# A change to a kernel

A Trainium2 kernel in raw Bass. Each change is traced through the code before it is run; then its result is given, and at the end why.

## The kernel

This version passes the check below.

~~~python
import numpy as np
import concourse.bass as bass
from concourse import mybir
from contextlib import ExitStack
def preln_attention_ffn(nc: bass.Bass, x_d, wqkv_d, bv_d, wout_d, bout_d, relk_d, relv_d, alphas_d,
                        wffn_d, bffn_d, lorab_d, out_d):
    f32, bf16 = mybir.dt.float32, mybir.dt.bfloat16
    ALU, ACT = mybir.AluOpType, mybir.ActivationFunctionType
    AX = mybir.AxisListType
    B, N, DIM = x_d.shape
    P = 128
    DH = relv_d.shape[1]
    VOCAB = relv_d.shape[0]
    MAXREL = (VOCAB - 1) // 2
    NP = wqkv_d.shape[0]
    H = 2 * NP
    ORDER = alphas_d.shape[1] // H
    TOPK = 32
    ROUNDS = TOPK // 8
    SCALE = DH ** -0.5
    E_ = 8
    R_ = lorab_d.shape[0] // E_
    SCALING = 16 / R_
    EPS = 1e-5
    T = N // P
    TILES = B * T
    HEADS = B * H
    BODY = 4
    ITS = HEADS // BODY
    LOW = -3.0e38
    WIN = 192
    EXT = 2 * P + MAXREL - 1
    EDGE0, EDGE1 = MAXREL - 1, P - 1
    FFN = DIM + E_ + R_
    LATE = P + 2 * ORDER
    xT_d = nc.dram_tensor("xT_scratch", (P, B * N), f32).ap()
    cols_d = nc.dram_tensor("cols_scratch", (P, NP * 4), f32).ap()
    late_d = nc.dram_tensor("late_scratch", (NP, LATE), f32).ap()
    band_d = [nc.dram_tensor(f"band_scratch{i}", (P, T * EXT), f32).ap() for i in range(BODY)]
    diag_d = [nc.dram_tensor(f"diag_scratch{i}", (P, T * 2 * P), f32).ap() for i in range(BODY)]
    ctx = ExitStack()
    with ctx:
        def sb(name, shape, dt=f32):
            return ctx.enter_context(nc.sbuf_tensor(name, shape, dt))
        def sem(name):
            return ctx.enter_context(nc.semaphore(name))
        ident = sb("ident", [P, P])
        ones = sb("ones", [P, WIN])
        left = sb("left", [P, MAXREL + WIN])
        relk = sb("relk", [P, VOCAB])
        relv = sb("relv", [P, 2, DH])
        relv0 = sb("relv0", [P, DH])
        colt = sb("colt", [P, NP, 4])
        bqk = sb("bqk", [P, NP, 2])
        late_sb = sb("late_sb", [1, NP, LATE])
        bv_sb = sb("bv_sb", [1, NP * P])
        al_sb = sb("al_sb", [1, NP * 2 * ORDER])
        zeros = sb("zeros", [P, 2 * P * T])
        x_sb = sb("x_sb", [P, TILES, DIM])
        stats = sb("stats", [P, TILES, 6])
        mv = sb("mv", [P, TILES, 2])
        std = sb("std", [P, TILES])
        rstd = sb("rstd", [P, TILES])
        xn = sb("xn", [P, TILES, DIM])
        xnT = sb("xnT", [P, B * N])
        w_sb = [sb(f"w_sb{i}", [P, 3 * P]) for i in range(2)]
        xT = [sb(f"xT{i}", [P, N]) for i in range(2)]
        cols = [sb(f"cols{i}", [P, 4]) for i in range(2)]
        late = [sb(f"late{i}", [P, LATE]) for i in range(2)]
        q_sb = [sb(f"q_sb{i}", [P, N]) for i in range(2)]
        k_sb = [sb(f"k_sb{i}", [P, T, N]) for i in range(2)]
        v_sb = [sb(f"v_sb{i}", [P, T, P]) for i in range(2)]
        band = [sb(f"band{i}", [P, T * EXT]) for i in range(BODY)]
        skew = [sb(f"skew{i}", [P, T, N]) for i in range(BODY)]
        s_sb = [sb(f"s_sb{i}", [P, T, N]) for i in range(BODY)]
        top8 = [sb(f"top8_{i}", [P, T, ROUNDS * 8]) for i in range(2)]
        work = [sb(f"work{t}", [P, 2, N]) for t in range(T)]
        nmax = [sb(f"nmax{i}", [P, T]) for i in range(2)]
        rsum = [sb(f"rsum{i}", [P, T]) for i in range(2)]
        rinv = [sb(f"rinv{i}", [P, T]) for i in range(2)]
        e_sb = [sb(f"e_sb{i}", [P, T, N]) for i in range(2)]
        a_sb = [sb(f"a_sb{i}", [P, T, N]) for i in range(BODY)]
        aT = [sb(f"aT{i}", [P, T, N]) for i in range(2)]
        lefts = [sb(f"lefts{i}", [P, MAXREL + WIN]) for i in range(2)]
        diag = [sb(f"diag{i}", [P, T, P + 1]) for i in range(BODY)]
        diagT = [sb(f"diagT{i}", [P, N]) for i in range(2)]
        v1 = sb("v1", [P, T, 2, DH])
        v2 = sb("v2", [P, T, 2, DH])
        u1 = sb("u1", [P, T, DH])
        u2 = [sb(f"u2_{i}", [P, T, DH]) for i in range(2)]
        u3 = [sb(f"u3_{i}", [P, T, DH]) for i in range(2)]
        u23 = sb("u23", [P, T, DH])
        res = sb("res", [P, HEADS, T, DH])
        wout = sb("wout", [P, NP, DIM])
        bout = sb("bout", [P, DIM])
        wffn = sb("wffn", [P, FFN])
        bffn = sb("bffn", [P, DIM + E_])
        lorab = sb("lorab", [E_ * R_, DIM])
        rcur = [sb(f"rcur{t}", [P, H, DH]) for t in range(T)]
        rT = [sb(f"rT{t}", [P, NP, P]) for t in range(T)]
        y_sb = x_sb
        agg = [sb(f"agg{t}", [P, 2]) for t in range(T)]
        yn = [sb(f"yn{t}", [P, DIM]) for t in range(T)]
        ynT = [sb(f"ynT{t}", [P, P]) for t in range(T)]
        base = [sb(f"base{t}", [P, FFN]) for t in range(T)]
        lmax = [sb(f"lmax{t}", [P, 1]) for t in range(T)]
        gate = [sb(f"gate{t}", [P, E_]) for t in range(T)]
        gsum = [sb(f"gsum{t}", [P, 2]) for t in range(T)]
        gbf = [sb(f"gbf{t}", [P, E_], bf16) for t in range(T)]
        z_sb = [sb(f"z_sb{t}", [P, P]) for t in range(T)]
        zT = [sb(f"zT{t}", [E_ * R_, P]) for t in range(T)]
        o_sb = [sb(f"o_sb{t}", [P, DIM]) for t in range(T)]
        def pb(name):
            return ctx.enter_context(nc.psum_tensor(name, [P, 512], f32))
        ps_s, ps_t, ps_g, ps_qk, ps_p, ps_v = (pb(n) for n in ("ps_s", "ps_t", "ps_g", "ps_qk", "ps_p", "ps_v"))
        ps_r = ctx.enter_context(nc.psum_tensor("ps_r", [P, T, 512], f32))
        ps_x, ps_e, ps_f = [ps_s, ps_qk], [ps_t, ps_g], [ps_p, ps_v]
        ps_y = [ps_r[:, t, 0:DIM] for t in range(T)]
        consts_in = sem("consts_in")
        x_in = sem("x_in")
        made = sem("made")
        scratch_zero = sem("scratch_zero")
        tables = sem("tables")
        alpha_exp = sem("alpha_exp")
        tables_out = sem("tables_out")
        dve_p = sem("dve_p")
        std_done = sem("std_done")
        xn_done = sem("xn_done")
        xnT_ready = sem("xnT_ready")
        xnT_saved = sem("xnT_saved")
        xT_out = sem("xT_out")
        pair_in = [sem("pair_in0"), sem("pair_in1")]
        late_in = [sem("late_in0"), sem("late_in1")]
        qk_ready, qk_saved = sem("qk_ready"), sem("qk_saved")
        v_ready, v_saved, v_biased = sem("v_ready"), sem("v_saved"), sem("v_biased")
        p_ready, band_saved = sem("p_ready"), sem("band_saved")
        band_out = [sem(f"band_out{i}") for i in range(BODY)]
        skew_in = [sem(f"skew_in{i}") for i in range(BODY)]
        s_ready, s_saved = sem("s_ready"), sem("s_saved")
        s_added = sem("s_added")
        top_step = sem("top_step")
        nmax_done, exp_done = sem("nmax_done"), sem("exp_done")
        masked, rinv_done = sem("masked"), sem("rinv_done")
        normed = sem("normed")
        diag_out = [sem(f"diag_out{i}") for i in range(BODY)]
        diag_in = [sem(f"diag_in{i}") for i in range(BODY)]
        t_ready, t_saved = sem("t_ready"), sem("t_saved")
        g_ready, g_saved = sem("g_ready"), sem("g_saved")
        left_done, left_summed = sem("left_done"), sem("left_summed")
        r1_ready, r2_ready, r3_ready = sem("r1_ready"), sem("r2_ready"), sem("r3_ready")
        r1_saved, r2_saved, r3_saved = sem("r1_saved"), sem("r2_saved"), sem("r3_saved")
        u_done = sem("u_done")
        summed = sem("summed")
        passed = sem("passed")
        xb_done = sem("xb_done")
        rcur_done = sem("rcur_done")
        rT_ready, rT_saved = sem("rT_ready"), sem("rT_saved")
        y_ready, y_done = sem("y_ready"), sem("y_done")
        y_stats = sem("y_stats")
        std2_done = sem("std2_done")
        yn_done, ynT_ready, ynT_saved = sem("yn_done"), sem("ynT_ready"), sem("ynT_saved")
        f_ready, f_saved = sem("f_ready"), sem("f_saved")
        lmax_done, gate_exp = sem("lmax_done"), sem("gate_exp")
        z_done, zT_ready, zT_saved = sem("z_done"), sem("zT_ready"), sem("zT_saved")
        l_ready, o_done = sem("l_ready"), sem("o_done")
        out_sent = [sem(f"out_sent{t}") for t in range(T)]
        block = ctx.enter_context(nc.Block())
        def sweep(eng, slot):
            for it in (-1, 0, 1):
                for s in range(BODY):
                    slot(it, s)
            with eng.Fori(2, ITS - 2) as it:
                for s in range(BODY):
                    slot(it, s)
            for it in (ITS - 2, ITS - 1, ITS):
                for s in range(BODY):
                    slot(it, s)
        def there(it, s):
            return not isinstance(it, int) or 0 <= BODY * it + s < HEADS
        def wait(eng, semaphore, each, it, s):
            if not isinstance(it, int) or BODY * it + s >= 0:
                eng.wait_ge(semaphore, it * (BODY * each) + (s + 1) * each)
        def wait_pair(eng, semaphore, each, it, s):
            if not isinstance(it, int) or BODY * it + s >= 0:
                eng.wait_ge(semaphore, it * (2 * each) + (s // 2 + 1) * each)
        def wait_dma(eng, ring, it, s):
            if not isinstance(it, int) or BODY * it + s >= 0:
                eng.wait_ge(ring[s % BODY], it * 16 + (s // BODY + 1) * 16)
        def wait_pair_dma(eng, ring, each, it, s):
            if not isinstance(it, int) or BODY * it + s >= 0:
                p = s // 2
                eng.wait_ge(ring[p % 2], it * each + (p // 2 + 1) * each)
        def batches(eng, body):
            body(0)
            with eng.Fori(1, B) as b:
                body(b)
        def reach(eng, semaphore, value):
            if not isinstance(value, int) or value > 0:
                eng.wait_ge(semaphore, value)
        def settle(eng):
            eng.sem_inc(passed)
        CONSTS = 13
        MADE = 7 + BODY
        @block.sync
        def _(sp):
            sp.dma_start(x_sb[:], x_d.rearrange("b (t p) d -> p (b t) d", p=P)).then_inc(x_in, 16)
            for dst, src in ((relk[0:DH, :], relk_d), (relk[DH:P, :], relk_d), (relv[:, 0, :], relv_d[0:P, :]), (relv[:, 1, :], relv_d[0:P, :]),
                             (relv0[:], relv_d[P:P + 1, :].to_broadcast([P, DH])),
                             (bqk[:], wqkv_d[:, :, 3 * P:3 * P + 2].rearrange("h p c -> p h c")),
                             (bv_sb[:], bv_d), (al_sb[:], alphas_d),
                             (wout[:], wout_d.rearrange("(h p) n -> p h n", p=P)),
                             (bout[:], bout_d.to_broadcast([P, DIM])), (wffn[:], wffn_d),
                             (bffn[:], bffn_d.to_broadcast([P, DIM + E_])), (lorab[:], lorab_d)):
                sp.dma_start(dst, src).then_inc(consts_in, 16)
            sp.wait_ge(made, MADE)
            for i in range(BODY):
                sp.dma_start(diag_d[i], zeros[:]).then_inc(scratch_zero, 16)
            sp.wait_ge(tables, 1)
            sp.dma_start(cols_d, colt[:].rearrange("p h c -> p (h c)")).then_inc(tables_out, 16)
            sp.dma_start(late_d.rearrange("h c -> (h c)").unsqueeze(0), late_sb[:].rearrange("p h c -> p (h c)")).then_inc(tables_out, 16)
            sp.wait_ge(xnT_saved, TILES // 4)
            sp.dma_start(xT_d, xnT[:]).then_inc(xT_out, 16)
            sp.wait_ge(xT_out, 16)
            sp.wait_ge(tables_out, 32)
            sp.wait_ge(scratch_zero, 16 * BODY)
            def load_pair(it, s):
                par = (s // 2) % 2
                pair = it * 2 + s // 2
                hp, b = pair % NP, pair // NP
                wait_pair(sp, v_ready, 1, it, s - 4)
                settle(sp)
                wait_pair(sp, qk_saved, 5, it, s - 4)
                settle(sp)
                sp.dma_start(w_sb[par][:], wqkv_d[bass.ds(hp, 1), :, 0:3 * P].rearrange("h p c -> p (h c)")
                             ).then_inc(pair_in[par], 16)
                sp.dma_start(cols[par][:], cols_d[:, bass.ds(hp * 4, 4)]).then_inc(pair_in[par], 16)
                sp.dma_start(xT[par][:], xT_d[:, bass.ds(b * N, N)]).then_inc(pair_in[par], 16)
            def load_late(it, s):
                par = (s // 2) % 2
                hp = (it * 2 + s // 2) % NP
                wait_pair(sp, v_biased, 1, it, s - 4)
                settle(sp)
                wait(sp, u_done, 1, it, s - 3)
                settle(sp)
                wait(sp, summed, 3, it, s - 3)
                settle(sp)
                sp.dma_start(late[par][:], late_d[bass.ds(hp, 1), :].to_broadcast([P, LATE])
                             ).then_inc(late_in[par], 16)
            load_pair(0, 0)
            def slot(it, s):
                if there(it, s - 1):
                    r = (s - 1) % BODY
                    wait(sp, normed, T, it, s - 1)
                    settle(sp)
                    wait_dma(sp, diag_in, it, s - 1 - BODY)
                    src = a_sb[r][:].rearrange("p t n -> p (t n)")
                    src = bass.AP(src.tensor, 0, [[T * N, P], [N + MAXREL, T], [1, WIN]])
                    dst = bass.AP(diag_d[r].tensor, MAXREL, [[T * 2 * P, P], [WIN, T], [1, WIN]])
                    sp.dma_start(dst, src).then_inc(diag_out[r], 16)
                if there(it, s + 2):
                    r = (s + 2) % BODY
                    wait_dma(sp, band_out, it, s + 2)
                    settle(sp)
                    wait(sp, s_added, 1, it, s + 2 - BODY)
                    src = bass.AP(band_d[r].tensor, P - 1, [[T * EXT - 1, P], [EXT, T], [1, WIN]])
                    dst = bass.AP(skew[r][:].tensor, 0, [[T * N, P], [N + MAXREL, T], [1, WIN]])
                    sp.dma_start(dst, src).then_inc(skew_in[r], 16)
                if s % 2 == 0 and there(it, s):
                    load_late(it, s)
                if s % 2 == 1 and there(it, s + 5):
                    load_pair(it, s + 5)
                if there(it, s - 1):
                    r = (s - 1) % BODY
                    wait_dma(sp, diag_out, it, s - 1)
                    settle(sp)
                    wait(sp, g_ready, 1, it, s - 1 - BODY)
                    src = bass.AP(diag_d[r].tensor, 1, [[T * 2 * P + 1, P], [2 * P, T], [1, P]])
                    sp.dma_start(diag[r][:, :, 1:P + 1], src).then_inc(diag_in[r], 16)
                if there(it, s + 3):
                    r = (s + 3) % BODY
                    wait(sp, band_saved, 5, it, s + 3)
                    settle(sp)
                    wait_dma(sp, skew_in, it, s + 3 - BODY)
                    sp.dma_start(band_d[r], band[r][:]).then_inc(band_out[r], 16)
            sweep(sp, slot)
            def send(b):
                for t in range(T):
                    reach(sp, o_done, b * T + (t + 1))
                    settle(sp)
                    sp.dma_start(out_d[bass.ds(b, 1), t * P:(t + 1) * P, :].rearrange("b p d -> p (b d)"),
                                 o_sb[t][:]).then_inc(out_sent[t], 16)
            batches(sp, send)
            for t in range(T):
                sp.wait_ge(out_sent[t], 16 * B)
        @block.gpsimd
        def _(pool):
            nc.gpsimd.memset(ones[:], 1.0).then_inc(made, 1)
            pool.wait_ge(made, 1)
            nc.gpsimd.affine_select(out=ident[:], in_=ones[:, 0:P], compare_op=ALU.is_equal, fill=0.0, base=0,
                                    pattern=[[-1, P]], channel_multiplier=1).then_inc(made, 1)
            for a, n, base in ((0, MAXREL, -MAXREL), (MAXREL, WIN, P - MAXREL)):
                nc.gpsimd.affine_select(out=left[:, a:a + n], in_=ones[:, 0:n], compare_op=ALU.is_ge, fill=0.0,
                                        base=base, pattern=[[-1, n]], channel_multiplier=1).then_inc(made, 1)
            nc.gpsimd.memset(v1[:], 0.0).then_inc(made, 1)
            nc.gpsimd.memset(v2[:], 0.0).then_inc(made, 1)
            for i in range(BODY):
                nc.gpsimd.memset(skew[i][:], 0.0).then_inc(made, 1)
            nc.gpsimd.memset(zeros[:], 0.0).then_inc(made, 1)
            pool.wait_ge(x_in, 16)
            pool.wait_ge(consts_in, 16 * CONSTS)
            pool.wait_ge(made, MADE)
            def slot(it, s):
                if there(it, s - 1):
                    r, par = (s - 1) % BODY, (s - 1) % 2
                    wait(pool, rinv_done, 1, it, s - 1)
                    settle(pool)
                    for t in range(T):
                        nc.gpsimd.tensor_scalar(a_sb[r][:, t, :], a_sb[r][:, t, :], rinv[par][:, t:t + 1], 1.0,
                                                ALU.mult, ALU.mult).then_inc(normed, 1)
                if there(it, s - 1):
                    r, par = (s - 1) % BODY, (s - 1) % 2
                    wait(pool, left_summed, T, it, s - 3)
                    wait(pool, normed, T, it, s - 1)
                    nc.gpsimd.tensor_tensor(lefts[par][:, 0:MAXREL], a_sb[r][:, 0, 0:MAXREL], left[:, 0:MAXREL],
                                            ALU.mult).then_inc(left_done, 1)
                    nc.gpsimd.tensor_tensor(lefts[par][:, MAXREL:MAXREL + WIN], a_sb[r][:, 1, 0:WIN],
                                            left[:, MAXREL:MAXREL + WIN], ALU.mult).then_inc(left_done, 1)
                if there(it, s + 1):
                    r = (s + 1) % BODY
                    wait_dma(pool, skew_in, it, s + 1)
                    wait(pool, s_saved, 1, it, s + 1)
                    nc.gpsimd.tensor_tensor(s_sb[r][:], s_sb[r][:], skew[r][:], ALU.add).then_inc(s_added, 1)
                if s % 2 == 1 and there(it, s - 1):
                    par = ((s - 1) // 2) % 2
                    wait_pair(pool, v_saved, 1, it, s - 1)
                    wait_pair_dma(pool, late_in, 16, it, s - 1)
                    nc.gpsimd.tensor_tensor(v_sb[par][:], v_sb[par][:],
                                            late[par][:, 0:P].unsqueeze(1).to_broadcast([P, T, P]),
                                            ALU.add).then_inc(v_biased, 1)
                if there(it, s - 3):
                    par = (s - 3) % 2
                    c = P + ((s - 3) % 2) * ORDER
                    alpha0 = late[((s - 3) // 2) % 2][:, c:c + 1]
                    wait_pair_dma(pool, late_in, 16, it, s - 3)
                    wait(pool, u_done, 1, it, s - 3)
                    settle(pool)
                    flat = "p t d -> p (t d)"
                    wait(pool, summed, 3, it, s - 4)
                    settle(pool)
                    nc.gpsimd.tensor_scalar(u1[:], v1[:, :, par, :], alpha0, 1.0,
                                            ALU.mult, ALU.mult).then_inc(summed, 1)
                    nc.gpsimd.tensor_tensor(u23[:], u2[par][:], u3[par][:], ALU.add).then_inc(summed, 1)
                    pool.wait_ge(summed, it * (3 * BODY) + (3 * (s - 3) + 2))
                    settle(pool)
                    nc.gpsimd.tensor_tensor(res[:, bass.ds(it * BODY + (s - 3), 1), :, :].rearrange("p k t d -> p (k t d)"),
                                            u1[:].rearrange(flat), u23[:].rearrange(flat), ALU.add).then_inc(summed, 1)
            sweep(pool, slot)
            pool.wait_ge(xn_done, TILES)
            nc.gpsimd.tensor_tensor(x_sb[:], x_sb[:], bout[:].unsqueeze(1).to_broadcast([P, TILES, DIM]),
                                    ALU.add).then_inc(xb_done, 1)
            pool.wait_ge(summed, 3 * HEADS)
            def gather(b):
                for t in range(T):
                    reach(pool, rT_ready, (b - 1) * (2 * T) + (2 * t + 2))
                    nc.gpsimd.tensor_copy(rcur[t][:], res[:, bass.ds(b * H, H), t, :]).then_inc(rcur_done, 1)
            batches(pool, gather)
        @block.scalar
        def _(act):
            act.wait_ge(consts_in, 16 * CONSTS)
            nc.scalar.activation(late_sb[:, :, P:LATE], al_sb[:].rearrange("p (h c) -> p h c", h=NP), ACT.Exp,
                                 scale=-1.0).then_inc(alpha_exp, 1)
            act.wait_ge(dve_p, 2 * TILES + 1)
            nc.scalar.activation(std[:], mv[:, :, 1], ACT.Sqrt).then_inc(std_done, 1)
            for g in range(TILES // 4):
                act.wait_ge(xnT_ready, g + 1)
                nc.scalar.copy(xnT[:, g * 4 * P:(g + 1) * 4 * P], ps_x[g % 2][:]).then_inc(xnT_saved, 1)
            def slot(it, s):
                def alpha(j):
                    c = P + (s % 2) * ORDER + j
                    return late[((s - 2) // 2) % 2][:, c:c + 1]
                flat = "p t d -> p (t d)"
                def save_k(par, t, ranges):
                    for a, n, col in ranges:
                        nc.scalar.activation(k_sb[par][:, t, a:a + n], ps_qk[:, N + a:N + a + n], ACT.Identity,
                                             bias=cols[par][:, col:col + 1], scale=SCALE).then_inc(qk_saved, 1)
                def save(ready, dst, col, t, saved):
                    act.wait_ge(ready, it * (T * BODY) + (T * (s - 2) + t + 1))
                    o = col + (s % 2) * DH
                    nc.scalar.copy(dst[:, t, s % 2, :], ps_r[:, t, o:o + DH]).then_inc(saved, 1)
                def exponent(t):
                    par = s % 2
                    wait(act, nmax_done, 1, it, s)
                    wait(act, masked, T, it, s - 2)
                    nc.scalar.activation(e_sb[par][:, t, :], s_sb[s % BODY][:, t, :], ACT.Exp,
                                         bias=nmax[par][:, t:t + 1], scale=1.0).then_inc(exp_done, 1)
                if there(it, s + 3):
                    r = (s + 3) % BODY
                    wait(act, p_ready, 1, it, s + 3)
                    wait_dma(act, band_out, it, s + 3 - BODY)
                    dst = bass.AP(band[r][:].tensor, EDGE0, [[T * EXT, P], [EXT + EDGE1 - EDGE0, T], [1, VOCAB]])
                    nc.scalar.copy(dst, ps_p[:, 0:T * VOCAB].rearrange("p (t c) -> p t c", t=T)).then_inc(band_saved, 1)
                if there(it, s - 2):
                    par = s % 2
                    wait(act, g_ready, 1, it, s - 2)
                    wait(act, r1_ready, T, it, s - 4)
                    nc.scalar.copy(diagT[par][:], ps_g[:, 0:N]).then_inc(g_saved, 1)
                if there(it, s):
                    exponent(0)
                if there(it, s):
                    exponent(1)
                if there(it, s - 2):
                    wait(act, summed, 3, it, s - 4)
                    for t in range(T):
                        save(r1_ready, v1, 0, t, r1_saved)
                if there(it, s + 3):
                    r = (s + 3) % BODY
                    for t, left_n in ((0, EDGE0), (1, EDGE1)):
                        o, c, right_n = t * EXT, t * VOCAB, EXT - VOCAB - left_n
                        nc.scalar.copy(band[r][:, o:o + left_n],
                                       ps_p[:, c:c + 1].to_broadcast([P, left_n])).then_inc(band_saved, 1)
                        nc.scalar.copy(band[r][:, o + left_n + VOCAB:o + EXT],
                                       ps_p[:, c + VOCAB - 1:c + VOCAB].to_broadcast([P, right_n])).then_inc(band_saved, 1)
                if there(it, s - 2):
                    save(r2_ready, v2, P, 0, r2_saved)
                if there(it, s - 2):
                    save(r2_ready, v2, P, 1, r2_saved)
                if there(it, s - 1):
                    par = (s - 1) % 2
                    wait(act, t_ready, 1, it, s - 1)
                    wait(act, r3_ready, T, it, s - 3)
                    nc.scalar.copy(aT[par][:].rearrange("p c n -> p (c n)"), ps_t[:]).then_inc(t_saved, 1)
                if there(it, s - 1):
                    r, par = (s - 1) % BODY, (s - 1) % 2
                    wait(act, left_done, T, it, s - 1)
                    wait(act, g_ready, 1, it, s - 1 - BODY)
                    for t, a, n in ((0, 0, MAXREL), (1, MAXREL, WIN)):
                        nc.scalar.activation(lefts[par][:, a:a + n], lefts[par][:, a:a + n], ACT.Copy,
                                             accum_out=diag[r][:, t, 0:1]).then_inc(left_summed, 1)
                if there(it, s - 2):
                    par = s % 2
                    if s % 2 == 0:
                        wait_pair_dma(act, late_in, 16, it, s - 2)
                    wait(act, r3_ready, T, it, s - 2)
                    nc.scalar.activation(u3[par][:], ps_r[:, :, 2 * P + par * DH:2 * P + (par + 1) * DH], ACT.Copy,
                                         scale=alpha(2)).then_inc(r3_saved, 1)
                if there(it, s + 2):
                    r = (s + 2) % BODY
                    wait(act, s_ready, 1, it, s + 2)
                    wait(act, masked, T, it, s + 2 - BODY)
                    nc.scalar.copy(s_sb[r][:].rearrange(flat), ps_s[:]).then_inc(s_saved, 1)
                if there(it, s - 2):
                    par = s % 2
                    wait(act, r2_saved, T, it, s - 2)
                    nc.scalar.activation(u2[par][:], v2[:, :, par, :], ACT.Copy,
                                         scale=alpha(1)).then_inc(u_done, 1)
                if s % 2 == 1 and there(it, s + 3):
                    wait_pair(act, qk_ready, 1, it, s + 3)
                    save_k((s // 2) % 2, 1, ((0, N - WIN, 2), (N - WIN, WIN, 1)))
                if s % 2 == 0 and there(it, s + 4):
                    wait_pair(act, qk_ready, 1, it, s + 4)
                    wait(act, s_ready, 1, it, s + 1)
                    nc.scalar.activation(q_sb[(s // 2) % 2][:], ps_qk[:, 0:N], ACT.Identity, bias=cols[(s // 2) % 2][:, 0:1],
                                         scale=1.0).then_inc(qk_saved, 1)
                    save_k((s // 2) % 2, 0, ((0, WIN, 1), (WIN, N - WIN, 3)))
                if s % 2 == 1 and there(it, s + 1):
                    par = ((s + 1) // 2) % 2
                    wait_pair(act, v_ready, 1, it, s + 1)
                    wait(act, r1_ready, T, it, s - 2)
                    nc.scalar.copy(v_sb[par][:].rearrange("p t d -> p (t d)"), ps_v[:, 0:N]).then_inc(v_saved, 1)
            sweep(act, slot)
            def save_res(b):
                for t in range(T):
                    for half in range(2):
                        reach(act, y_ready, (b - 1) * T + (t + 1))
                        act.wait_ge(rT_ready, b * (2 * T) + (2 * t + half + 1))
                        nc.scalar.copy(rT[t][:, half * NP // 2:(half + 1) * NP // 2, :].rearrange("p h n -> p (h n)"),
                                       ps_x[half][:]).then_inc(rT_saved, 1)
            batches(act, save_res)
            act.wait_ge(y_stats, 1)
            nc.scalar.activation(std[:], mv[:, :, 1], ACT.Sqrt).then_inc(std2_done, 1)
            def second(b):
                for t in range(T):
                    act.wait_ge(ynT_ready, b * T + (t + 1))
                    nc.scalar.copy(ynT[t][:], ps_e[t][:, 0:P]).then_inc(ynT_saved, 1)
                    act.wait_ge(lmax_done, b * T + (t + 1))
                    nc.scalar.activation(gate[t][:], base[t][:, DIM:DIM + E_], ACT.Exp, bias=lmax[t][:, 0:1],
                                         scale=1.0, accum_out=gsum[t][:, 0:1]).then_inc(gate_exp, 1)
                    act.wait_ge(zT_ready, b * T + (t + 1))
                    nc.scalar.mul(zT[t][:], ps_e[t][0:E_ * R_, P:2 * P], SCALING).then_inc(zT_saved, 1)
            batches(act, second)
        @block.vector
        def _(dve):
            steps = [0]
            def own(ins):
                steps[0] += 1
                ins.then_inc(dve_p, 1)
                dve.wait_ge(dve_p, steps[0])
            dve.wait_ge(x_in, 16)
            for i in range(TILES):
                own(nc.vector.bn_stats(stats[:, i, :], x_sb[:, i, :]))
                own(nc.vector.bn_aggr(mv[:, i, :], stats[:, i, :]))
            own(nc.vector.tensor_scalar(mv[:, :, 1], mv[:, :, 1], EPS, None, ALU.add))
            dve.wait_ge(consts_in, 16 * CONSTS)
            own(nc.vector.tensor_tensor(relv[:], relv[:], relv0[:].unsqueeze(1).to_broadcast([P, 2, DH]), ALU.subtract))
            own(nc.vector.tensor_copy(colt[:, :, 0], bqk[:, :, 0]))
            own(nc.vector.tensor_scalar(colt[:, :, 1], bqk[:, :, 1], SCALE, None, ALU.mult))
            own(nc.vector.tensor_scalar(colt[:, :, 2], colt[:, :, 1], relk[:, 0:1], None, ALU.add))
            own(nc.vector.tensor_scalar(colt[:, :, 3], colt[:, :, 1], relk[:, VOCAB - 1:VOCAB], None, ALU.add))
            own(nc.vector.tensor_tensor(late_sb[:, :, 0:DH], bv_sb[:].rearrange("p (h c) -> p h c", h=NP)[:, :, 0:DH],
                                        relv0[0:1, :].unsqueeze(1).to_broadcast([1, NP, DH]), ALU.add))
            own(nc.vector.tensor_tensor(late_sb[:, :, DH:P], bv_sb[:].rearrange("p (h c) -> p h c", h=NP)[:, :, DH:P],
                                        relv0[0:1, :].unsqueeze(1).to_broadcast([1, NP, DH]), ALU.add))
            dve.wait_ge(alpha_exp, 1)
            own(nc.vector.tensor_scalar(late_sb[:, :, P:LATE], late_sb[:, :, P:LATE], 1.0, None, ALU.add))
            own(nc.vector.reciprocal(late_sb[:, :, P:LATE], late_sb[:, :, P:LATE]))
            for t in range(T):
                last = nc.vector.memset(z_sb[t][:], 0.0)
            last.then_inc(tables, 1)
            dve.wait_ge(std_done, 1)
            own(nc.vector.reciprocal(rstd[:], std[:]))
            for i in range(TILES):
                nc.vector.tensor_scalar(xn[:, i, :], x_sb[:, i, :], mv[:, i, 0:1], rstd[:, i:i + 1],
                                        ALU.subtract, ALU.mult).then_inc(xn_done, 1)
            STEPS = T * (2 * ROUNDS - 1)
            def divide(it, s):
                wait(dve, normed, T, it, s - 2)
                wait(dve, masked, T, it, s)
                nc.vector.reciprocal(rinv[s % 2][:], rsum[s % 2][:]).then_inc(rinv_done, 1)
            def slot(it, s):
                if there(it, s - 1) and not there(it, s):
                    divide(it, s - 1)
                if not there(it, s):
                    return
                par, r = s % 2, s % BODY
                m = top8[par]
                def own_step(i):
                    dve.wait_ge(top_step, i + 1)
                wait(dve, s_added, 1, it, s)
                settle(dve)
                if there(it, s - 1):
                    dve.wait_ge(top_step, STEPS)
                    dve.sem_clear(top_step)
                step = 0
                for n in range(ROUNDS):
                    for t in range(T):
                        src = s_sb[r][:, t, :] if n == 0 else work[t][:, (n - 1) % 2, :]
                        if n:
                            own_step(step - T)
                        nc.vector.max(m[:, t, 8 * n:8 * n + 8], src).then_inc(top_step, 1)
                        step += 1
                    if n == 0 and there(it, s - 1):
                        divide(it, s - 1)
                    if n < ROUNDS - 1:
                        for t in range(T):
                            src = s_sb[r][:, t, :] if n == 0 else work[t][:, (n - 1) % 2, :]
                            own_step(step - T)
                            nc.vector.match_replace(work[t][:, n % 2, :], m[:, t, 8 * n:8 * n + 8], src,
                                                    LOW).then_inc(top_step, 1)
                            step += 1
                    if n == 0:
                        wait(dve, exp_done, T, it, s - 2)
                        nc.vector.tensor_scalar(nmax[par][:], m[:, :, 0], -1.0, None, ALU.mult).then_inc(nmax_done, 1)
                wait(dve, exp_done, T, it, s)
                wait(dve, t_ready, 1, it, s - BODY)
                wait_dma(dve, diag_out, it, s - BODY)
                wait(dve, left_done, T, it, s - BODY)
                for t in range(T):
                    own_step(step - T + t)
                    nc.vector.scalar_tensor_tensor(a_sb[r][:, t, :], s_sb[r][:, t, :],
                                                   m[:, t, TOPK - 1:TOPK], e_sb[par][:, t, :], ALU.is_ge, ALU.mult,
                                                   accum_out=rsum[par][:, t:t + 1]).then_inc(masked, 1)
            sweep(dve, slot)
            dve.wait_ge(xb_done, 1)
            base_steps = steps[0]
            def add_attention(b):
                for t in range(T):
                    i = b * T + t
                    dve.wait_ge(y_ready, b * T + (t + 1))
                    y = y_sb[:, bass.ds(i, 1), :].rearrange("p i d -> p (i d)")
                    nc.vector.tensor_tensor(y, ps_y[t], y, ALU.add).then_inc(y_done, 1)
                    dve.wait_ge(y_done, b * T + (t + 1))
                    settle(dve)
                    nc.vector.bn_stats(stats[:, t, :], y).then_inc(dve_p, 1)
                    dve.wait_ge(dve_p, b * (3 * T) + (base_steps + 3 * t + 1))
                    settle(dve)
                    nc.vector.bn_aggr(agg[t][:], stats[:, t, :]).then_inc(dve_p, 1)
                    dve.wait_ge(dve_p, b * (3 * T) + (base_steps + 3 * t + 2))
                    settle(dve)
                    nc.vector.tensor_copy(mv[:, bass.ds(i, 1), :].rearrange("p i d -> p (i d)"), agg[t][:]).then_inc(dve_p, 1)
                    dve.wait_ge(dve_p, b * (3 * T) + (base_steps + 3 * t + 3))
            batches(dve, add_attention)
            nc.vector.tensor_scalar(mv[:, :, 1], mv[:, :, 1], EPS, None, ALU.add).then_inc(y_stats, 1)
            dve.wait_ge(std2_done, 1)
            base2 = base_steps + 3 * TILES
            nc.vector.reciprocal(rstd[:], std[:]).then_inc(dve_p, 1)
            dve.wait_ge(dve_p, base2 + 1)
            def second(b):
                for t in range(T):
                    i = b * T + t
                    k0 = base2 + 1 + 3 * t
                    y = y_sb[:, bass.ds(i, 1), :].rearrange("p i d -> p (i d)")
                    nc.vector.tensor_scalar(yn[t][:], y, mv[:, bass.ds(i, 1), 0:1].rearrange("p i d -> p (i d)"),
                                            rstd[:, bass.ds(i, 1)], ALU.subtract, ALU.mult).then_inc(yn_done, 1)
                    dve.wait_ge(f_ready, b * T + (t + 1))
                    nc.vector.tensor_tensor(base[t][:, 0:DIM + E_], ps_f[t][:, 0:DIM + E_], bffn[:],
                                            ALU.add).then_inc(dve_p, 1)
                    nc.vector.tensor_copy(base[t][:, DIM + E_:FFN], ps_f[t][:, DIM + E_:FFN]).then_inc(dve_p, 1)
                    dve.wait_ge(dve_p, b * (3 * T) + (k0 + 2))
                    nc.vector.tensor_reduce(lmax[t][:], base[t][:, DIM:DIM + E_], AX.X, ALU.max, negate=True).then_inc(lmax_done, 1)
                    dve.wait_ge(gate_exp, b * T + (t + 1))
                    nc.vector.reciprocal(gsum[t][:, 1:2], gsum[t][:, 0:1]).then_inc(dve_p, 1)
                    dve.wait_ge(dve_p, b * (3 * T) + (k0 + 3))
                    nc.vector.tensor_scalar(gbf[t][:], gate[t][:], gsum[t][:, 1:2], None, ALU.mult).then_inc(f_saved, 1)
                    dve.wait_ge(f_saved, b * T + (t + 1))
                    nc.vector.tensor_tensor(z_sb[t][:, 0:E_ * R_].rearrange("p (e r) -> p e r", e=E_), gbf[t][:].unsqueeze(2).to_broadcast([P, E_, R_]),
                                            base[t][:, DIM + E_:FFN].unsqueeze(1).to_broadcast([P, E_, R_]),
                                            ALU.mult).then_inc(z_done, 1)
                    dve.wait_ge(l_ready, b * T + (t + 1))
                    nc.vector.tensor_tensor(base[t][:, 0:DIM], base[t][:, 0:DIM], y, ALU.add).then_inc(y_done, 1)
                    dve.wait_ge(y_done, b * T + (TILES + t + 1))
                    reach(dve, out_sent[t], b * 16)
                    nc.vector.tensor_tensor(o_sb[t][:], ps_y[t], base[t][:, 0:DIM],
                                            ALU.add).then_inc(o_done, 1)
            batches(dve, second)
        @block.tensor
        def _(pe):
            mm, transpose = nc.tensor.matmul, nc.tensor.transpose
            pe.wait_ge(made, MADE)
            for g in range(TILES // 4):
                pe.wait_ge(xn_done, 4 * (g + 1))
                if g >= 2:
                    pe.wait_ge(xnT_saved, g - 1)
                for i in range(4):
                    last = transpose(ps_x[g % 2][:, i * P:(i + 1) * P], xn[:, 4 * g + i, :], ident[:])
                last.then_inc(xnT_ready, 1)
            pe.wait_ge(xnT_saved, TILES // 4)
            pe.wait_ge(tables, 1)
            def slot(it, s):
                def power(src, col, saved, ready):
                    par = s % 2
                    for t, c in ((0, 0), (0, 1), (1, 0), (1, 1)):
                        if t == 0:
                            reach_head(saved, s - 2, c)
                        last = mm(ps_r[:, t, col:col + P], aT[par][:, c, t * P:(t + 1) * P],
                                  src[:, c, :, :].rearrange("p h d -> p (h d)"), start=(c == 0), stop=(c == T - 1))
                        if c == T - 1:
                            last.then_inc(ready, 1)
                def reach_head(semaphore, j, c):
                    pe.wait_ge(semaphore, it * (T * BODY) + (T * j + c + 1))
                def scores(t):
                    j = s + 2
                    pair, h = (j // 2) % 2, (j % 2) * DH
                    return mm(ps_s[:, t * N:(t + 1) * N], q_sb[pair][h:h + DH, t * P:(t + 1) * P],
                              k_sb[pair][h:h + DH, t, :], start=True, stop=True)
                if there(it, s + 3):
                    j = s + 3
                    pair, h = (j // 2) % 2, (j % 2) * DH
                    wait_pair(pe, qk_saved, 5, it, j - 2)
                    pe.wait_ge(qk_saved, it * 10 + ((j // 2) * 5 + 1))
                    wait(pe, band_saved, 5, it, j - 1)
                    for t in range(T):
                        last = mm(ps_p[:, t * VOCAB:(t + 1) * VOCAB], q_sb[pair][h:h + DH, t * P:(t + 1) * P],
                                  relk[h:h + DH, :], start=True, stop=True)
                    last.then_inc(p_ready, 1)
                if there(it, s - 2):
                    r = (s - 2) % BODY
                    wait_dma(pe, diag_in, it, s - 2)
                    wait(pe, left_summed, T, it, s - 2)
                    wait(pe, g_saved, 1, it, s - 3)
                    for t in range(T):
                        last = transpose(ps_g[:, t * P:(t + 1) * P], diag[r][:, t, 0:P], ident[:])
                    last.then_inc(g_ready, 1)
                if there(it, s - 2):
                    j = s - 2
                    par, pair = j % 2, (j // 2) % 2
                    wait(pe, t_saved, 1, it, j)
                    wait_pair(pe, v_biased, 1, it, j)
                    wait(pe, r3_saved, 1, it, j - 1)
                    for t in range(T):
                        for c in range(T):
                            mm(ps_r[:, t, 0:P], aT[par][:, c, t * P:(t + 1) * P], v_sb[pair][:, c, :],
                               start=(c == 0), stop=False)
                if there(it, s - 2):
                    par = s % 2
                    wait(pe, g_saved, 1, it, s - 2)
                    for t in range(T):
                        mm(ps_r[:, t, 0:P], diagT[par][:, t * P:(t + 1) * P], relv[:].rearrange("p h d -> p (h d)"),
                           start=False, stop=True).then_inc(r1_ready, 1)
                if there(it, s + 2):
                    wait_pair(pe, qk_saved, 5, it, s + 2)
                    wait(pe, s_saved, 1, it, s + 1)
                    scores(0)
                if there(it, s - 2):
                    power(v1, P, r1_saved, r2_ready)
                if there(it, s - 1):
                    r, par = (s - 1) % BODY, (s - 1) % 2
                    wait(pe, normed, T, it, s - 1)
                    wait(pe, t_saved, 1, it, s - 2)
                    for c in range(T):
                        for t in range(T):
                            last = transpose(ps_t[:, c * N + t * P:c * N + (t + 1) * P],
                                             a_sb[r][:, t, c * P:(c + 1) * P], ident[:])
                    last.then_inc(t_ready, 1)
                if there(it, s - 2):
                    power(v2, 2 * P, r2_saved, r3_ready)
                if there(it, s + 2):
                    scores(1).then_inc(s_ready, 1)
                if s % 2 == 0 and there(it, s + 4):
                    pair = (s // 2) % 2
                    wait_pair_dma(pe, pair_in, 48, it, s + 4)
                    wait_pair(pe, qk_saved, 5, it, s + 2)
                    mm(ps_qk[:, 0:N], w_sb[pair][:, 0:P], xT[pair][:], start=True, stop=True)
                    mm(ps_qk[:, N:2 * N], w_sb[pair][:, P:2 * P], xT[pair][:], start=True,
                       stop=True).then_inc(qk_ready, 1)
                if s % 2 == 0 and there(it, s + 2):
                    pair = ((s + 2) // 2) % 2
                    wait_pair(pe, v_saved, 1, it, s)
                    for c in range(T):
                        last = mm(ps_v[:, c * P:(c + 1) * P], xT[pair][:, c * P:(c + 1) * P],
                                  w_sb[pair][:, 2 * P:3 * P], start=True, stop=True)
                    last.then_inc(v_ready, 1)
            sweep(pe, slot)
            pe.wait_ge(r3_saved, HEADS)
            pe.wait_ge(s_saved, HEADS)
            pe.wait_ge(qk_saved, 5 * HEADS // 2)
            def project(b):
                for t in range(T):
                    pe.wait_ge(rcur_done, b * T + (t + 1))
                    for half in range(2):
                        reach(pe, rT_saved, b * (2 * T) + (2 * t + half - 1))
                        for i in range(NP // 2):
                            h = half * NP // 2 + i
                            last = transpose(ps_x[half][:, i * P:(i + 1) * P],
                                             rcur[t][:, 2 * h:2 * h + 2, :].rearrange("p a d -> p (a d)"), ident[:])
                        last.then_inc(rT_ready, 1)
                    pe.wait_ge(rT_saved, b * (2 * T) + (2 * t + 2))
                    reach(pe, y_done, (b - 1) * T + (t + 1))
                    for h in range(NP):
                        last = mm(ps_y[t], rT[t][:, h, :], wout[:, h, :],
                                  start=(h == 0), stop=(h == NP - 1))
                    last.then_inc(y_ready, 1)
            batches(pe, project)
            pe.wait_ge(y_done, TILES)
            def second(b):
                for t in range(T):
                    pe.wait_ge(yn_done, b * T + (t + 1))
                    transpose(ps_e[t][:, 0:P], yn[t][:], ident[:]).then_inc(ynT_ready, 1)
                    pe.wait_ge(ynT_saved, b * T + (t + 1))
                    mm(ps_f[t][:, 0:FFN], ynT[t][:], wffn[:], start=True, stop=True).then_inc(f_ready, 1)
                    pe.wait_ge(z_done, b * T + (t + 1))
                    transpose(ps_e[t][:, P:2 * P], z_sb[t][:], ident[:]).then_inc(zT_ready, 1)
                    pe.wait_ge(zT_saved, b * T + (t + 1))
                    mm(ps_y[t], zT[t][:], lorab[:], start=True, stop=True).then_inc(l_ready, 1)
            batches(pe, second)
def kernel(L0_attn_x, L0_attn_Wqkv, L0_attn_bqkv, L0_attn_Wout, L0_attn_bout, L0_attn_rel_k_emb,
           L0_attn_rel_v_emb, L0_attn_alphas_raw, L0_ffn_base_w, L0_ffn_base_b, L0_ffn_lora_A, L0_ffn_lora_B,
           L0_ffn_router_w, L0_ffn_router_b):
    import concourse.bacc as bacc
    from concourse.bass_utils import run_bass_kernel_spmd
    f = {k: np.asarray(v) for k, v in dict(
        x=L0_attn_x, wqkv=L0_attn_Wqkv, bqkv=L0_attn_bqkv, wout=L0_attn_Wout, bout=L0_attn_bout,
        relk=L0_attn_rel_k_emb, relv=L0_attn_rel_v_emb, alphas=L0_attn_alphas_raw, bw=L0_ffn_base_w,
        bb=L0_ffn_base_b, la=L0_ffn_lora_A, lb=L0_ffn_lora_B, rw=L0_ffn_router_w, rb=L0_ffn_router_b).items()}
    inner, dim = f["wqkv"].shape[0] // 3, f["wqkv"].shape[1]
    pairs = inner // 128
    w = f["wqkv"].reshape(3, pairs, 128, dim).transpose(1, 3, 0, 2).reshape(pairs, dim, 3 * 128)
    bqk = f["bqkv"].reshape(3, pairs, 128)[:2].transpose(1, 2, 0)
    ins = {
        "x": f["x"],
        "wqkv": np.concatenate([w, bqk], axis=2),
        "bv": f["bqkv"][None, 2 * inner:],
        "wout": f["wout"].T,
        "bout": f["bout"][None, :],
        "relk": f["relk"][::-1].T,
        "relv": f["relv"][::-1],
        "alphas": f["alphas"].T.reshape(1, -1),
        "wffn": np.concatenate([f["bw"].T, f["rw"].T, f["la"]], axis=1),
        "bffn": np.concatenate([f["bb"], f["rb"]])[None, :],
        "lorab": f["lb"].reshape(-1, f["lb"].shape[2]),
    }
    nc = bacc.Bacc("TRN2", target_bir_lowering=False, num_devices=1)
    arrays, args = {}, []
    for name, a in ins.items():
        a = np.ascontiguousarray(a)
        arrays[f"in_{name}"] = a
        args.append(nc.dram_tensor(f"in_{name}", a.shape, mybir.dt.from_np(a.dtype), kind="ExternalInput").ap())
    args.append(nc.dram_tensor("out_0", f["x"].shape, mybir.dt.float32, kind="ExternalOutput").ap())
    preln_attention_ffn(nc, *args)
    r = run_bass_kernel_spmd(nc, [arrays], core_ids=[0])
    return r.results[0]["out_0"]
~~~

## The check

Each version is built for the chip and then run in the instruction-level simulator with its race detector on. The run must end, and the outputs must be finite and agree with the reference within bounds. A version can fail by a data race, a semaphore race, a deadlock, NaN or inf, wrong values, a read of memory that it has not written, or a refusal by the build. The simulator fills memory that was never written with NaN and refuses most reads of bytes that still belong to an earlier tile. The race detector takes semaphore waits and drains, with what follows from them, as order. Queue order serves between TensorE's matmuls and transposes, except in the row-tile case below; on another engine it does not order a compute instruction's write after an earlier compute instruction's read, whatever the distance. It also counts as data races, when nothing orders them, two engines on one PSUM bank and 32-partition quadrant, reads included; two matmuls from different row tiles of one tiling mode into one bank and quadrant; and two Pool instructions in which different Q7 cores both read or both write the same 16 partitions, the cores being counted from each operand's start partition. A wait on an engine's compute instruction covers its earlier compute instructions. Most reads of SBUF or PSUM bytes last written under another tensor's name are refused, padding included.

## Change 1, to the kernel above

~~~diff
--- before.py
+++ after.py
@@ -242,6 +242,8 @@
                 settle(sp)
                 wait(sp, u_done, 1, it, s - 3)
                 settle(sp)
+                wait(sp, r3_saved, 1, it, s - 3)
+                settle(sp)
                 wait(sp, summed, 3, it, s - 3)
                 settle(sp)
                 sp.dma_start(late[par][:], late_d[bass.ds(hp, 1), :].to_broadcast([P, LATE])
@@ -344,6 +346,8 @@
                     wait_pair_dma(pool, late_in, 16, it, s - 3)
                     wait(pool, u_done, 1, it, s - 3)
                     settle(pool)
+                    wait(pool, r3_saved, 1, it, s - 3)
+                    settle(pool)
                     flat = "p t d -> p (t d)"
                     wait(pool, summed, 3, it, s - 4)
                     settle(pool)
@@ -383,6 +387,13 @@
                     for a, n, col in ranges:
                         nc.scalar.activation(k_sb[par][:, t, a:a + n], ps_qk[:, N + a:N + a + n], ACT.Identity,
                                              bias=cols[par][:, col:col + 1], scale=SCALE).then_inc(qk_saved, 1)
+                def left_sum(t):
+                    r, par = (s - 1) % BODY, (s - 1) % 2
+                    a, n = ((0, MAXREL), (MAXREL, WIN))[t]
+                    wait(act, left_done, T, it, s - 1)
+                    wait(act, g_ready, 1, it, s - 1 - BODY)
+                    nc.scalar.activation(lefts[par][:, a:a + n], lefts[par][:, a:a + n], ACT.Copy,
+                                         accum_out=diag[r][:, t, 0:1]).then_inc(left_summed, 1)
                 def save(ready, dst, col, t, saved):
                     act.wait_ge(ready, it * (T * BODY) + (T * (s - 2) + t + 1))
                     o = col + (s % 2) * DH
@@ -422,20 +433,22 @@
                                        ps_p[:, c + VOCAB - 1:c + VOCAB].to_broadcast([P, right_n])).then_inc(band_saved, 1)
                 if there(it, s - 2):
                     save(r2_ready, v2, P, 0, r2_saved)
+                if there(it, s - 1):
+                    left_sum(0)
                 if there(it, s - 2):
                     save(r2_ready, v2, P, 1, r2_saved)
+                if there(it, s - 1):
+                    left_sum(1)
                 if there(it, s - 1):
                     par = (s - 1) % 2
                     wait(act, t_ready, 1, it, s - 1)
                     wait(act, r3_ready, T, it, s - 3)
                     nc.scalar.copy(aT[par][:].rearrange("p c n -> p (c n)"), ps_t[:]).then_inc(t_saved, 1)
-                if there(it, s - 1):
-                    r, par = (s - 1) % BODY, (s - 1) % 2
-                    wait(act, left_done, T, it, s - 1)
-                    wait(act, g_ready, 1, it, s - 1 - BODY)
-                    for t, a, n in ((0, 0, MAXREL), (1, MAXREL, WIN)):
-                        nc.scalar.activation(lefts[par][:, a:a + n], lefts[par][:, a:a + n], ACT.Copy,
-                                             accum_out=diag[r][:, t, 0:1]).then_inc(left_summed, 1)
+                if there(it, s - 2):
+                    par = s % 2
+                    wait(act, r2_saved, T, it, s - 2)
+                    nc.scalar.activation(u2[par][:], v2[:, :, par, :], ACT.Copy,
+                                         scale=alpha(1)).then_inc(u_done, 1)
                 if there(it, s - 2):
                     par = s % 2
                     if s % 2 == 0:
@@ -448,11 +461,6 @@
                     wait(act, s_ready, 1, it, s + 2)
                     wait(act, masked, T, it, s + 2 - BODY)
                     nc.scalar.copy(s_sb[r][:].rearrange(flat), ps_s[:]).then_inc(s_saved, 1)
-                if there(it, s - 2):
-                    par = s % 2
-                    wait(act, r2_saved, T, it, s - 2)
-                    nc.scalar.activation(u2[par][:], v2[:, :, par, :], ACT.Copy,
-                                         scale=alpha(1)).then_inc(u_done, 1)
                 if s % 2 == 1 and there(it, s + 3):
                     wait_pair(act, qk_ready, 1, it, s + 3)
                     save_k((s // 2) % 2, 1, ((0, N - WIN, 2), (N - WIN, WIN, 1)))
~~~

### Trace

1. The diff, hunk by hunk.
 - SP `load_late`: a new wait `r3_saved` for head s-3, plus a `settle`, before the DMA into `late[par]`.
 - Pool head s-3 block: a new wait `r3_saved` for s-3, plus a `settle`, before `u1`, `u23` and `res`.
 - Scalar: a new helper `left_sum(t)` with the `left_done` and `g_ready` waits. It touches `lefts`, `diag[r][:, t, 0:1]` and `left_summed`.
 - Scalar: `left_sum(0)` now follows the r2 save of t=0 and `left_sum(1)` the save of t=1, both before the `aT` copy. The old loop is removed.
 - Scalar: the `u2` activation (`v2`, `alpha(1)`, `u_done`) moves from after the `s_sb` copy to just before the `u3` block. No shape, bank or tensor is new.

2. Does `u2` now read `late` before its DMA lands? The wait `wait_pair_dma(act, late_in, 16, it, s - 2)` stands in the `u3` block, which now follows `u2`. At it=0, s=2 (head 0), `u2` reads `late[0]` column P+1 with no direct Scalar wait on `late_in[0]`. Another chain must carry the order. Earlier in the slot `save(r1_ready, v1, 0, t, r1_saved)` waits `r1_ready >= 1`, then 2. The matmuls that increment it follow PE's `wait_pair(pe, v_biased, 1, it, j)`, here `v_biased >= 1`. Pool issues that increment at slot 1 after `wait_pair_dma(pool, late_in, 16, it, s - 1)`, here `late_in[0] >= 16`. So DMA, Pool add, PE, Scalar are ordered by waits.

3. The same for a middle trip, it=5, s=0: head 18, pair 9, parity 1. `alpha` takes `late[((0-2)//2)%2]`, which is `late[1]`. Scalar needs `r1_ready >= 5*8 - 4 + 1 = 37`, then 38, which are head 18's increments. PE first waits `v_biased >= 10 + (-1) + 1 = 10`, the increment of pair 9. Pool gave it at it=4, s=3 after `late_in[1] >= 64 + (1//2+1)*16 = 80`. Parity 1 DMAs are pairs 1, 3, 5, 7, 9: five times 16. The count is exact, and the next parity 1 DMA cannot be in flight (step 4). Head 19 at s=1 uses the same pair. At the last trip it=ITS, s=0 and 1, the same sums name the last pair. The chain holds on every trip.

4. Can the next `late` DMA overtake a reader? At even s it replaces the pair of heads s-4 and s-3. Readers: the Pool bias add (`v_biased`), `u2` (`u_done`), `u3`, and Pool's `alpha0` (`summed`). Formerly `u_done` came after `u3` on Scalar and covered it; now `u2` is first. The new `wait(sp, r3_saved, 1, it, s - 3)` covers `u3` of head s-3, and earlier ones. For s=4 mod 4, written as it=1, s=0, its value is 4-3+1 = 2, both heads of pair 0. `u3` gives one increment per head, so the unit is right.

5. Pool reads `u3[par]` in `u23`. With `u_done` ahead of `u3`, that wait alone no longer shows `u3` written. The new Pool wait on `r3_saved` for s-3 is in front of it: at it=1, s=0 head 1 needs 2. It also covers r1 and r2 saves. The other uses of `u_done` are only the SP wait, handled above.

6. WAR on `u2[par]`, `u3[par]` and `v2[:, :, par]`: the writer of head s-2 reuses the bytes of head s-4. Scalar's `wait(act, summed, 3, it, s - 4)` stands earlier in the slot, and those three increments end with Pool reads that followed `u_done` and `r3_saved` of s-4. The `u2` read of fresh `v2` has `wait(act, r2_saved, T, it, s - 2)`, still directly before it. Those bytes are safe both ways.

7. `left_sum` data: each t waits for both `left_done` increments of head s-1, then works in place on its own range (0:MAXREL, or MAXREL on by WIN). Pool's rewrite of `lefts[par]` waits `left_summed` T of s-3, both ranges. The accumulator column 0 of `diag[r]` is disjoint from the DMA's columns 1:P+1. Its earlier PE reader was head s-5, covered by `g_ready` at s-1-BODY. PE's read waits `left_summed` T. The order t=0 then t=1 is kept, so counts mean the same.

8. Can the earlier `left_done` wait close a cycle? In slot s Scalar stops for head s-1 with `r2_saved` t=1 not yet given. `left_done(s-1)` needs Pool `normed(s-1)`, hence `rinv_done(s-1)`, and `left_summed(s-3)` from Scalar slot s-2. Vector's divide in its slot s needs `s_added(s)`, `masked(s-1)` and `normed(s-3)`. `s_added(s)` needs `s_saved(s)`, Scalar slot s-2; `masked(s-1)` needs `exp_done(s-1)`, Scalar slot s-1. Pool's slot s-1 tail needs `u_done` and `r3_saved` of s-4, also Scalar slot s-2. Nothing there needs PE's `power(v2)` of slot s, which is what `r2_saved` t=1 releases. `g_ready(s-5)` is PE slot s-3. No cycle appears.

9. Does the `u2` move or the SP wait block? `u2` waits only for Scalar's own earlier saves. SP's `r3_saved(s-3)` comes in Scalar slot s-1, whose `u3` needs `r3_ready(s-3)` from PE slot s-1 and a `late_in` already issued at SP slot s-3 or s-2. The event is earlier than the old `u_done`. At it=0, s=0 and 2 the index s-3 is negative and the wait is skipped; at it=0, s=3 Pool waits `r3_saved >= 1`, given in Scalar slot 2. Progress is kept.

10. PSUM: `left_sum` and `u2` touch SBUF only. The `ps_r` bank hand-over is unchanged: PE writes bank 0 for `power(v2)` after `r2_saved` t=0, while Scalar reads bank 1; PE reaches bank 1 after the second `reach_head`. `ps_t` is read under `t_ready(s-1)` and rewritten after `t_saved`. No new bank meeting arises.

11. Edges and legality: `there(it, s - 1)` at it=0, s=0 is false, and at it=ITS, s=0 gives head HEADS-1 with r=3, par=1, as before. The operands are the same Copy activations. `r3_saved` is never cleared, and each of its waits names a value of one monotone stream from one engine, so there is no semaphore race. `passed` gains increments but nobody waits on it; its total is not formable, as HEADS is not printed.

12. Weighing: the riskiest access is the `u2` read of `late` ahead of the direct `late_in` wait. It is closed by PE's `wait_pair(pe, v_biased, 1, it, j)` behind `r1_ready`. The lost cover of `u3` is restored by the two new `r3_saved` waits. The arithmetic is unchanged, so a pass is expected.

Verdict before the run: it passes the check (chance of passing: 92 in 100).

### Result

The version passed the check.

## Why change 1 passed

A near version failed with a data race:

~~~text
RaceCondition: Single-core race (core 0)
READ(u3_0) without proper synchronization with prior op WRITE(u3_0) which is Activation instruction #2665, but this READ is only synchronized with Activation instructions through #2664.
Prior Instruction I-2175 : ACT Activation wait:S[r3_ready]>=250 out=[dt.float32@u3_0_set:[[128, 128], [1, 128]]] in=[dt.float32@ps_r_set+256:[[1024, 128], [512, 2], [1, 64]], 0, dt.float32@late0_set+130:[[134, 128], [1, 1]], 0] func=ActivationFunctionType.Copy  update:S[r3_saved]++1
[cut]
~~~

From that version to this one:

~~~diff
--- before.py
+++ after.py
@@ -243,4 +243,6 @@
                 wait(sp, u_done, 1, it, s - 3)
                 settle(sp)
+                wait(sp, r3_saved, 1, it, s - 3)
+                settle(sp)
                 wait(sp, summed, 3, it, s - 3)
                 settle(sp)
@@ -344,4 +346,6 @@
                     wait_pair_dma(pool, late_in, 16, it, s - 3)
                     wait(pool, u_done, 1, it, s - 3)
+                    settle(pool)
+                    wait(pool, r3_saved, 1, it, s - 3)
                     settle(pool)
                     flat = "p t d -> p (t d)"
@@ -458,9 +462,4 @@
                     wait(act, masked, T, it, s + 2 - BODY)
                     nc.scalar.copy(s_sb[r][:].rearrange(flat), ps_s[:]).then_inc(s_saved, 1)
-                if s % 2 == 1 and there(it, s + 1):
-                    par = ((s + 1) // 2) % 2
-                    wait_pair(act, v_ready, 1, it, s + 1)
-                    wait(act, r1_ready, T, it, s - 2)
-                    nc.scalar.copy(v_sb[par][:].rearrange("p t d -> p (t d)"), ps_v[:, 0:N]).then_inc(v_saved, 1)
                 if s % 2 == 1 and there(it, s + 3):
                     wait_pair(act, qk_ready, 1, it, s + 3)
@@ -472,4 +471,9 @@
                                          scale=1.0).then_inc(qk_saved, 1)
                     save_k((s // 2) % 2, 0, ((0, WIN, 1), (WIN, N - WIN, 3)))
+                if s % 2 == 1 and there(it, s + 1):
+                    par = ((s + 1) // 2) % 2
+                    wait_pair(act, v_ready, 1, it, s + 1)
+                    wait(act, r1_ready, T, it, s - 2)
+                    nc.scalar.copy(v_sb[par][:].rearrange("p t d -> p (t d)"), ps_v[:, 0:N]).then_inc(v_saved, 1)
             sweep(act, slot)
             def save_res(b):
~~~

The place most easily broken is Pool's read of `u3[par]` in `nc.gpsimd.tensor_tensor(u23[:], u2[par][:], u3[par][:], ALU.add)`. In the kernel before the change, `u2` with `u_done` stood after the `u3` activation on Scalar. The check's rule, "A wait on an engine's compute instruction covers its earlier compute instructions", then let the `u_done` wait cover `u3` as well.

The change puts `u2` ahead of `u3`, so `u_done` no longer shows `u3` written. `wait(pool, r3_saved, 1, it, s - 3)` names the `u3` activation's own increment and closes the gap.

The near version lacks that line. It also lacks the SP wait and has the `v_sb` copy ahead of the `save_k` calls; neither difference orders Pool's read of `u3`. Its message gives a write of `u3_0` by ACT with `update:S[r3_saved]++1` as #2665, and a read synchronized only through #2664. The reader is the `u23` instruction, the only one in the code that reads `u3`, and #2664 is likely the `u2` activation next to it.

SP's `wait(sp, r3_saved, 1, it, s - 3)` gives direct cover before `late[par]`, which `u3` reads through `alpha(2)`, is overwritten. With Pool's new wait in place, SP's `wait(sp, summed, 3, it, s - 3)` already carries that order, because the `summed` increments of head s-3 follow Pool's wait on `r3_saved`. No message shows that fault alone (not run).

The early `u2` read of `late` is ordered through `late_in`, Pool's `v_biased`, PE, and `r1_ready`. A simulator pass settles nothing about the chip.

The trace in hindsight. The forecast was right. Step 5 decided it: `u_done` "alone no longer shows `u3` written", and the Pool wait closes this; the near version's message confirms it. Step 4 gives the matching SP argument.

Step 9 is false where it says the `late` load was "already issued at SP slot s-3 or s-2". `load_late(it, s)` runs at even s and loads the pair of head s. The pair of heads s-4 and s-3 is therefore issued at SP slot s-4. That is earlier, so the progress argument stands.

The counts 37, 38, 10 and 80 in step 3 recompute correctly. The pass settles, for the simulator, the doubts over a cycle in step 8 and over the early read of `late` in steps 2 and 3.

To carry over. When an activation whose semaphore also stood for an earlier activation on the same engine is moved ahead of it, check each reader and each overwriter that relied on that wait for a wait on the other activation's own semaphore, or another wait that covers that activation.
